# A change to a kernel

A Trainium2 kernel in raw Bass. Each change is traced through the code before it is run; then its result is given, and at the end why.

## The inputs

From the reference program:

~~~python
kernel_name = 'mk_adj_preln_d4_adj_r2_7baa1c'
~~~

The reference program's inputs, by name, type and shape:

~~~text
x: float32 [128, 64, 384]
adj: float32 [128, 64, 64]
L0_gnn_W_left: float32 [2, 384, 384]
L0_gnn_W_right: float32 [2, 384, 384]
L0_gnn_W_lin: float32 [2, 384, 384]
L0_gnn_b_lin: float32 [2, 384]
L0_gnn_ln_a: float32 [2, 384]
L0_gnn_ln_b: float32 [2, 384]
L1_gnn_Wq: float32 [384, 384]
L1_gnn_bq: float32 [384]
L1_gnn_Wk: float32 [384, 384]
L1_gnn_bk: float32 [384]
L1_gnn_Wv: float32 [384, 384]
L1_gnn_bv: float32 [384]
L1_gnn_beta: float32 []
L2_gnn_Wl: float32 [2, 384, 384]
L2_gnn_bl: float32 [2, 384]
L2_gnn_Ws: float32 [2, 384, 384]
L2_gnn_bs: float32 [2, 384]
L2_gnn_Wr: float32 [2, 384, 384]
L2_gnn_br: float32 [2, 384]
L2_gnn_ln_w: float32 [2, 384]
L2_gnn_ln_b: float32 [2, 384]
L3_gnn_Wq: float32 [384, 384]
L3_gnn_Wk: float32 [384, 384]
L3_gnn_Wv: float32 [384, 384]
L3_gnn_bv: float32 [384]
L3_gnn_Wo: float32 [384, 384]
L3_gnn_bo: float32 [384]
~~~

## The kernel

This version passes the check below. Parts that the changes do not touch are left out, as marked.

~~~python
import itertools
from contextlib import ExitStack
import numpy as np
import concourse.bass as bass
from concourse import mybir
F32 = mybir.dt.float32
F32R = mybir.dt.float32r
ALU = mybir.AluOpType
ACT = mybir.ActivationFunctionType
AX = mybir.AxisListType
P = 128
S = 64
H = 384
C = H // P
B = 128
T = 4
GT = T * P
# ... lines 18 to 32 left out
K_ID, K_SIDE, K_TRI = range(3)
PHASES = [
    dict(kind="gnn", mats=(0, 1, 2), wT=2, wN=1, rows=(V_L0B0,), cols=(), norm=None, first=True, second=False),
    dict(kind="gnn", mats=(3, 4, 5), wT=2, wN=1, rows=(V_L0B1, V_L0A1, V_L0N1), cols=(V_L0A0, V_L0N0), norm=True,
         first=False, second=True),
    dict(kind="att1", mats=(7, 6, 8), wT=2, wN=1, rows=(V_BV,), cols=(V_BK, V_BQ), norm=None, first=False,
         second=False),
    dict(kind="gcn", mats=(9, 10, 11), wT=0, wN=3, rows=(V_BL0, V_BS0, V_BR0), cols=(), norm=None, first=True,
         second=False),
    dict(kind="gcn", mats=(12, 13, 14), wT=0, wN=3, rows=(V_BL1, V_BS1, V_BR1, V_G1, V_N1), cols=(V_G0, V_N0),
         norm=True, first=False, second=True),
    dict(kind="att3", mats=(16, 15, 17, 18), wT=2, wN=1, rows=(V_BV3, V_BO3), cols=(), norm=None, first=False,
# ... lines 45 to 47 left out
class Group:
    def __init__(self, turn, p):
        self.turn, self.p = turn, p
    def __add__(self, d):
        return Group(self.turn, self.p + d)
    @property
    def par(self):
        return self.p % 2
    @property
    def index(self):
        return self.turn * 2 + self.p
    @property
    def slot(self):
        return ((self.turn + self.p // 2) % 2) * 2 + self.p % 2
class Steps:
    def __init__(self, sem):
        self.sem, self.per, self.base = sem, 4, LEAD
    def at(self, g, k):
        return g.turn * (2 * self.per) + (g.p * self.per + k + 1 + self.base)
    def next_phase(self):
        self.base += NG * self.per
# ... lines 69 to 77 left out
def graph_layers(nc, x_in, adj, adj_t, w_all, v_all, v_cols, beta, masks, x_mid, z_mid, out):
    x_view = [t.rearrange("(g t p) f -> g p t f", p=P, t=T) for t in (x_in, x_mid, z_mid, out)]
    adjc_view = adj.rearrange("(g t a) q k -> g (a q) t k", t=T, a=2)
    adjt_view = adj_t.rearrange("(g t a) k q -> g (a k) t q", t=T, a=2)
    w_view = w_all.rearrange("m (c p) o -> m p c o", p=P)
    with ExitStack() as ctx:
        def sb(name, shape, dt=F32):
            return ctx.enter_context(nc.sbuf_tensor(name, shape, dt))
        def sem(name):
# ... lines 87 to 93 stand in the diff
        halfs = sb("halfs", [P, 2, T])
        x_ring = sb("x_ring", [P, 4, T, H])
        z_sb = sb("z_sb", [P, T, H])
        def f32r(first, *shape):
# ... lines 98 to 108 stand in the diff
        biasm = sb("biasm", [P, T, S])
        stats = sb("stats", [P, T, 6])
        mv = sb("mv", [P, T, 2])
        ve = sb("ve", [P, T])
        rstd = sb("rstd", [P, T])
        negb = sb("negb", [P, T])
        v_x = sb("v_x", [P, T, 2, PAIRS, 2 * HD + 2])
        ROOM = 17280
        room = sb("room", [P, ROOM])
        psum = ctx.enter_context(nc.psum_tensor("psum", [P, 8, 512], F32))
        pp = [psum[:, b, :] for b in (0, 1)]
        s_bank, tp, ob = psum[:, 2:6, 0:C * S], psum[:, 6, 0:H], psum[:, 7, :]
        at = [0]
        def take(*shape):
            n = int(np.prod(shape))
            view = room[:, at[0]:at[0] + n]
            at[0] += n
            assert at[0] <= ROOM, at[0]
            names = "abcde"[:len(shape)]
            if len(shape) == 1:
                return view
            return view.rearrange(f"p ({' '.join(names)}) -> p {' '.join(names)}",
                                  **dict(zip(names, shape)))
        q_T = take(2, C, GT)
        k_T = take(2, C, GT)
        s_sb = take(2, HEADS, S)
        p_T = take(PAIRS, P)
        o_n = take(2, H)
        mx = take(2, HEADS)
        am = take(2, HEADS)
        sums = take(2, HEADS)
        rinv = take(2, HEADS)
        at[0] = 0
        h_full = take(2, C, GT)
        n_T = take(C, T, 2, 2, S)
        lin = take(2, T, H + 1)
        sides = take(T, 2, S)
        v_sb = take(T, 2, S)
        ut, et = take(T, S), take(T, S)
        d_x = take(T, P)
        y4 = take(T, H)
        bstat4, bmv4 = take(T, 6), take(T, 2)
# ... lines 151 to 157 stand in the diff
        bstat4c, bmv4c = take(T, 6), take(T, 2)
        nmax4 = take(T)
# ... lines 160 to 166 stand in the diff
        boot, mask_in, par_in = sem("boot"), sem("mask_in"), sem("par_in")
        col_in, w_in, w_split = sem("col_in"), sem("w_in"), sem("w_split")
        v_set = sem("v_set")
        blocks_set = sem("blocks_set")
        init_done = sem("init_done")
        A = {n: s.at for n, s in st.items()}
        def done(ins, name):
            return ins.then_inc(st[name].sem, 1)
        def after(eng, name, g, k):
            eng.wait_ge(st[name].sem, A[name](g, k))
        def settle(eng):
            eng.sem_inc(settled, 1)
        def n_parts(ph):
            return ph["wT"] * C + ph["wN"] * T
        def set_per(ph):
# ... lines 182 to 188 stand in the diff
            used += "" if ph["norm"] else "bn ag ve rstd nb z "
# ... lines 190 to 196 stand in the diff
            ld["z_in"].used = bool(ph["norm"])
            ld["adj_in2"].used = kind == "gnn"
            st["pp"].per = n_parts(ph)
            st["evac_n"].per = ph["wN"] * T
            if ph["wT"]:
# ... lines 202 to 207 stand in the diff
            for s in (*st.values(), *ld.values()):
                s.next_phase()
        def reset():
            for s in st.values():
                s.base = LEAD
            for s in ld.values():
                s.base = 1
        def phases():
            reset()
            for n, ph in enumerate(PHASES):
# ... lines 218 to 220 left out
        def enter(eng, n):
            if n and not PHASES[n]["second"]:
                result = st[result_of(PHASES[n - 1])]
                eng.wait_ge(result.sem, result.base)
        def result_of(ph):
            return "z1" if ph["first"] else "xr"
# ... lines 227 to 234 left out
        T_SLOT, N_SLOT, H_SLOT = (0, 1, 2, 3, 4, 5), (6, 10, 11, 12), (7, 8, 9)
# ... lines 236 to 241 left out
        G_SLOT, GH_SLOT = (0, 1, 2, 3, 4, 5, 6, 7, 11, 12, 13, 14), (8, 9, 10)
# ... lines 243 to 248 left out
        def _(sp):
            sp.wait_ge(boot, 1)
            sp.dma_start(x_ring[:, 0], x_view[0][0]).then_inc(ld["x_in"].sem(Group(0, 0)), 16)
            sp.dma_start(mask[:], masks.rearrange("m p f -> p m f")).then_inc(mask_in, 16)
            sp.dma_start(beta_sb[:], beta.to_broadcast([P, 1])).then_inc(mask_in, 16)
            for n, ph in phases():
# ... lines 255 to 258 left out
                def load_x(src, g, index):
                    sp.wait_ge(ld["stored"].sem(g), ld["stored"].at(g + -4))
                    sp.dma_start(x_ring[:, bass.ds(g.slot, 1)].rearrange("p a t f -> p (a t) f"),
                                 src[bass.ds(index, 1)].rearrange("a p t f -> p (a t) f")).then_inc(
                                     ld["x_in"].sem(g), 16)
                def load_z(g, index):
                    after(sp, "th", g + -1, C - 1)
                    sp.dma_start(z_sb[:], zs[bass.ds(index, 1)].rearrange("a p t f -> p (a t) f")).then_inc(
                        ld["z_in"].sem(g), 16)
                def load_adj(ph, g, index):
                    sp.dma_start(adjc[:, g.par], adjc_view[bass.ds(index, 1)].rearrange(
                        "a p t k -> p (a t) k")).then_inc(ld["adj_in"].sem(g), 16)
                    if ph["kind"] == "gnn":
# ... lines 272 to 288 left out
                for i, r in enumerate(ph["rows"]):
                    sp.dma_start(rows[:, i], v_all[r:r + 1, :].to_broadcast([P, H])).then_inc(par_in, 16)
# ... lines 291 to 301 left out
                def body(g, one, two):
# ... lines 303 to 305 left out
                    dst = zs if ph["first"] else xd
# ... lines 307 to 335 left out
        def _(pool):
# ... lines 337 to 344 left out
            for n, ph in phases():
                kind = ph["kind"]
# ... lines 347 to 363 left out
                if kind == "gnn":
                    if ph["first"]:
                        nc.gpsimd.memset(d_x[:], 0.0).then_inc(blocks_set, 1)
                        nc.gpsimd.memset(lin[:, :, :, H:H + 1], 1.0).then_inc(blocks_set, 1)
                        pool.wait_ge(blocks_set, 2)
                    def sides_of(g):
# ... lines 370 to 373 left out
                        side = mask[:, K_SIDE].rearrange("p (s k) -> p s k", k=S)
# ... lines 375 to 389 left out
                            done(nc.gpsimd.tensor_tensor(d_x[r, :, r], et[r], biasc[r, g.par], ALU.mult), "dT")
# ... lines 391 to 393 left out
                        done(nc.gpsimd.tensor_tensor(root4, bmv4[:, :, 1], halfs[:, 0], ALU.pow), "sq")
                    def affine(g, t):
                        after(pool, "z1", g, t)
                        done(nc.gpsimd.tensor_tensor(y4[:, t], y4[:, t], rows[:, 1], ALU.mult), "m1")
                        after(pool, "m1", g, t)
                        done(nc.gpsimd.tensor_tensor(y4[:, t], y4[:, t], rows[:, 2], ALU.add), "m2")
# ... lines 400 to 415 left out
                elif kind.startswith("att"):
                    def shift(g, t):
                        b = t % 2
                        after(pool, "mxr", g, t)
                        if kind == "att3":
                            after(pool, "absr", g, t)
                        done(nc.gpsimd.tensor_tensor(s_sb[:, b], s_sb[:, b],
                                                     mx[:, b].unsqueeze(2).to_broadcast([P, HEADS, S]),
                                                     ALU.subtract), "sub")
                    def weigh(g, t):
                        b = t % 2
                        if kind == "att3":
                            after(pool, "ri", g, t)
                            done(nc.gpsimd.tensor_tensor(s_sb[:, b], s_sb[:, b],
                                                         rinv[:, b].unsqueeze(2).to_broadcast([P, HEADS, S]),
                                                         ALU.mult), "n0")
                    def add_to_x(g, t):
# ... lines 433 to 436 left out
                        if kind == "att1":
                            after(pool, "o", g, t)
                            settle(pool)
                            done(nc.gpsimd.tensor_tensor(x_t, x_t, o_n[:, t % 2], ALU.add), "xr")
                        else:
                            settle(pool)
                            done(nc.gpsimd.tensor_tensor(x_t, x_t, rows[:, 1], ALU.add), "xb")
# ... lines 444 to 455 left out
                        add_to_x(g, 2)
                        if one:
                            weigh(g + 1, 0)
                            shift(g + 1, 1)
                        add_to_x(g, 3)
                    shift(Group(0, 0), 0)
                    shift(Group(0, 0), 1)
# ... lines 463 to 471 stand in the diff
                        after(pool, "tp", G + -1, 0)
                        after(pool, "sm", G + -1, 0)
                        done(nc.gpsimd.tensor_tensor(dm, es, adjc[:, G.par], ALU.mult), "dd")
                        after(pool, "dd", G, 0)
                        after(pool, "ri", G + -1, 0)
                        eye = mask[:, K_TRI, S:2 * S].unsqueeze(1).to_broadcast([P, T, S])
                        done(nc.gpsimd.tensor_tensor(dj, dm, eye, ALU.mult), "dg")
                    def sigma_of(g):
                        after(pool, "vv", g, 0)
                        after(pool, "nbb", g + -1, 0)
                        after(pool, "z1", g + -1, T - 1)
                        done(nc.gpsimd.tensor_tensor(scl4c, vv4, halfs[:, 1], ALU.pow), "sq")
                    def affine(g, t):
                        after(pool, "z1", g, t)
                        done(nc.gpsimd.tensor_tensor(y4c[:, t], y4c[:, t], rows[:, 3], ALU.mult), "m1")
                        after(pool, "m1", g, t)
                        done(nc.gpsimd.tensor_tensor(y4c[:, t], y4c[:, t], rows[:, 4], ALU.add), "m2")
# ... lines 489 to 503 left out
        def _(pe):
            pe.wait_ge(boot, 1)
            pe.wait_ge(mask_in, 32)
            ident = mask[:, K_ID]
            for n, ph in phases():
                kind = ph["kind"]
                nT, nP = ph["wT"] * C, n_parts(ph)
                if kind == "gnn":
                    def turn_next(g, first=False):
# ... lines 513 to 516 left out
                        for c in range(C):
                            if c == 2:
                                after(pe, "relu", g, 0)
                            elif first:
                                if n:
                                    after(pe, "evac_n", g, -1)
                            elif c == 0:
                                after(pe, "evac_t", g + -1, 2 * C - 1)
                            else:
                                after(pe, "evac_n", g + -1, 0)
                            for t in range(T):
                                mm = nc.tensor.transpose(bank_of(g + 1, H_SLOT[c])[:, t * P:(t + 1) * P],
                                                         z_sb[:, t, c * P:(c + 1) * P], ident)
                            done(mm, "th")
                    def part(G, j, first=False, turned=True):
                        if j == 0:
                            after(pe, "lo", G, C - 1)
                        if j < 2:
                            if first:
                                after(pe, "relu", G, 2 - j)
# ... lines 537 to 548 left out
                        dst = bank_of(G, slot_of(j))
                        k = 0
                        for c in range(C):
                            for wpart, hpart in ((w_hi, h_hi2), (w_hi, h_lo2), (w_lo, h_hi2)):
                                if j < 2 * C:
                                    m, oc = divmod(j, C)
                                    mm = nc.tensor.matmul(dst, wpart[m][:, c, oc * P:(oc + 1) * P], hpart[G.par][:, c],
                                                          start=(k == 0), stop=(k == 3 * C - 1))
                                else:
                                    t = j - 2 * C
                                    mm = nc.tensor.matmul(dst[:, 0:H], hpart[G.par][:, c, t * P:(t + 1) * P],
# ... lines 560 to 562 left out
                    def score(G):
                        after(pe, "evac_t", G, 2 * C - 1)
                        after(pe, "mu", G + -1, 0)
                        for t in range(T):
                            for c in range(C):
                                for a in (0, 1):
                                    mm = nc.tensor.matmul(
# ... lines 570 to 573 left out
                    def mix(g, t):
                        if t == 0:
                            after(pe, "dT", g, 1)
                        after(pe, "evac_n", g, t)
                        after(pe, "z1", g + -1, t)
                        done(nc.tensor.matmul(psum[:, 4 + t, 0:H + 1], d_x[:, t], lin[:, g.par, t], start=True, stop=True),
                             "cx")
# ... lines 581 to 595 left out
                    if ph["first"]:
                        pe.wait_ge(blocks_set, 2)
# ... lines 598 to 606 left out
                if kind.startswith("att"):
                    third = kind == "att3"
                    part_slot, h_slot = (A3_SLOT, A3H_SLOT) if third else (A1_SLOT, A1H_SLOT)
                    def turn_next(g, c, first=False):
# ... lines 611 to 623 left out
                        dst = pp[c % 2] if first else bank_of(g + 1, h_slot[c])
                        for t in range(T):
                            mm = nc.tensor.transpose(dst[:, t * P:(t + 1) * P], z_sb[:, t, c * P:(c + 1) * P], ident)
                        done(mm, "th")
                    def part(G, j, first=False, turned=True):
# ... lines 629 to 666 left out
                        dst = bank_of(G, part_slot[j])
                        k = 0
                        for c in range(C):
                            for wpart, hpart in ((w_hi, h_hi2), (w_hi, h_lo2), (w_lo, h_hi2)):
                                if j < 2 * C:
                                    m, oc = divmod(j, C)
                                    mm = nc.tensor.matmul(dst, wpart[m][:, c, oc * P:(oc + 1) * P], hpart[G.par][:, c],
                                                          start=(k == 0), stop=(k == 3 * C - 1))
                                else:
                                    t = j - 2 * C
                                    mm = nc.tensor.matmul(dst[:, 0:H], hpart[G.par][:, c, t * P:(t + 1) * P],
# ... lines 678 to 680 left out
                    def score(g, t):
# ... lines 682 to 684 left out
                        for c in range(C):
                            for a in (0, 1):
                                own = slice(t * P + a * S, t * P + (a + 1) * S)
                                for j in range(HC):
                                    r = slice(j * HD, (j + 1) * HD)
                                    mm = nc.tensor.matmul(psum[a * S:(a + 1) * S, 2 + j, c * S:(c + 1) * S],
# ... lines 691 to 693 left out
                    def turn_p(g, t, half):
# ... lines 695 to 697 left out
                        for i in range(3):
                            u = 2 * (3 * half + i)
                            mm = nc.tensor.transpose(tp[:, i * P:(i + 1) * P],
                                                     s_sb[:, t % 2, u:u + 2].rearrange("p h k -> p (h k)"), ident)
                        done(mm, "tp")
                    def mix(g, t):
                        after(pe, "pt", g, 2 * t + 1)
                        after(pe, "evac_n", g, t)
                        after(pe, "olo" if third else "o", g, t - 1)
                        if third:
                            for c, a, v in itertools.product(range(C), (0, 1), (0, 1)):
                                w = 2 * c + v
                                mm = nc.tensor.matmul(
                                    ob[v * S:(v + 1) * S, c * P + a * S:c * P + (a + 1) * S],
                                    v_x[:, t, a, w, 0:2 * HD], p_T[:, w, a * S:(a + 1) * S],
                                    start=True, stop=True, skip_group_check=True)
                        else:
                            width = 2 * HD + 2
                            for w in range(PAIRS):
                                for a in (0, 1):
                                    own = slice(a * S, (a + 1) * S)
                                    mm = nc.tensor.matmul(ob[own, w * width:(w + 1) * width], p_T[:, w, own],
                                                          v_x[:, t, a, w], start=True, stop=True,
                                                          skip_group_check=True)
                        done(mm, "av")
                    def out(g, t, one, two):
# ... lines 724 to 734 left out
                        dst = bank_of(g + 1, Y_SLOT[t])
                        k = 0
                        for c in range(C):
                            for wpart, opart in ((w_hi, o_hi), (w_hi, o_lo), (w_lo, o_hi)):
                                mm = nc.tensor.matmul(dst[:, 0:H], opart[:, b, c * P:(c + 1) * P],
# ... lines 740 to 742 left out
                    def body(g, one, two):
# ... lines 744 to 765 left out
                        mix(g, 1)
# ... lines 767 to 775 left out
                        mix(g, 2)
# ... lines 777 to 782 left out
                        if third:
                            mix(g, 3)
                            project(9)
                        else:
                            project(9)
                            mix(g, 3)
# ... lines 789 to 808 left out
                else:
                    def turn_next(g, first=False):
# ... lines 811 to 814 left out
                        for c in range(C):
                            if c == 2:
                                after(pe, "relu", g, 0)
                            elif not first:
                                after(pe, "evac_n", g + -1, 6 + c)
                            elif n:
                                after(pe, "evac_n", g, -1)
                            for t in range(T):
                                mm = nc.tensor.transpose(bank_of(g + 1, GH_SLOT[c])[:, t * P:(t + 1) * P],
                                                         z_sb[:, t, c * P:(c + 1) * P], ident)
                            done(mm, "th")
# ... lines 826 to 831 stand in the diff
                            else:
                                after(pe, "evac_n", G + -1, 10 + j)
                        elif j < 8 or j >= 10:
                            after(pe, "evac_n", G, j - 2)
                        elif turned:
                            after(pe, "relu", G + 1, j - 7)
                        else:
                            after(pe, "evac_n", G, 15 - j)
# ... lines 840 to 848 stand in the diff
                    def score(G):
                        after(pe, "relu", G, C - 1)
                        after(pe, "ex", G + -1, T - 1)
                        for t in range(T):
                            for c in range(C):
                                for a in (0, 1):
                                    hh = h_full[:, G.par, c, t * P + a * S:t * P + (a + 1) * S]
                                    mm = nc.tensor.matmul(psum[a * S:(a + 1) * S, 2, t * S:(t + 1) * S], hh, hh,
                                                          start=(c == 0), stop=(c == C - 1))
# ... lines 858 to 882 stand in the diff
                            for j in range(2, 6):
                                part(g + 1, j)
                            turn_d(g + 1)
                            part(g + 1, 6)
                            part(g + 1, 7)
                            if two:
                                turn_next(g + 2)
                            for j in range(8, nP):
# ... lines 891 to 898 stand in the diff
                        part(Group(0, 0), j, first=True)
                    turn_d(Group(0, 0))
                    turn_next(Group(0, 1))
                    pe.wait_ge(w_split, 2 * w_total(n))
                    for j in range(8, nP):
                        part(Group(0, 0), j)
                    sweep(pe, body)
                    continue
        @block.scalar
        def _(act):
            act.wait_ge(boot, 1)
            for n, ph in phases():
                kind = ph["kind"]
                att = kind.startswith("att")
# ... lines 913 to 915 left out
                def normed(g, t):
                    if ph["norm"]:
                        return
                    if t == 0:
                        after(act, "nb", g, 0)
                        after(act, "th", g + -1, C - 1)
                    settle(act)
                    done(nc.scalar.activation(z_sb[:, t], x_ring[:, bass.ds(g.slot, 1), t].rearrange(
                        "p a f -> p (a f)"), ACT.Identity, bias=negb[:, t:t + 1], scale=rstd[:, t:t + 1]), "z")
                def activate(g, c):
                    after(act, "th", g, c)
                    dst = h_full[:, g.par, c]
                    src = bank_of(g + 1, (H_SLOT if kind == "gnn" else GH_SLOT)[c])
                    if ph["norm"]:
                        ins = nc.scalar.activation(dst, src, ACT.Relu, bias=cols[:, 1, c:c + 1],
                                                   scale=cols[:, 0, c:c + 1])
                    else:
                        ins = nc.scalar.activation(dst, src, ACT.Relu)
                    done(ins, "relu")
                if att:
                    third = kind == "att3"
                    def top_h(g, c, first=False):
                        after(act, "th", g, c)
                        src = pp[c % 2] if first else bank_of(g + 1, (A3H_SLOT if third else A1H_SLOT)[c])
                        done(nc.scalar.activation(h_hi2[g.par][:, c], src, ACT.Relu), "hi")
                    def keep_t(G, j):
                        after(act, "pp", G, j)
                        m, c = divmod(j, C)
                        dst = (k_T, q_T)[m][:, G.par, c]
                        src = bank_of(G, (A3_SLOT if third else A1_SLOT)[j])
                        if third:
                            ins = nc.scalar.activation(dst, src, ACT.Identity)
                        else:
                            ins = nc.scalar.activation(dst, src, ACT.Identity, bias=cols[:, m, c:c + 1])
# ... lines 950 to 953 left out
                    def keep_p(g, t, half):
                        after(act, "tp", g, 2 * t + half)
                        after(act, "av", g, t - 1)
                        done(nc.scalar.activation(p_T[:, 3 * half:3 * half + 3].rearrange("p i q -> p (i q)"), tp,
                                                  ACT.Identity), "pt")
                    def keep_o(g, t):
                        if third:
                            after(act, "av", g, t)
                            after(act, "y", g, t - 2)
                            done(nc.scalar.activation(o_hi[:, t % 2], ob[:, 0:H], ACT.Identity), "o")
# ... lines 964 to 1018 left out
                elif kind == "gnn":
                    def keep_n(G, j):
                        after(act, "pp", G, j)
                        side, c = divmod(j, C)
# ... lines 1023 to 1025 left out
                    def exps(G):
                        after(act, "t3", G, 0)
                        after(act, "dT", G + -1, 1)
                        done(nc.scalar.activation(et, ut, ACT.Exp, scale=1.0 / TEMPER), "ex")
                    def scaled(g, t):
                        after(act, "nbb", g, 0)
                        if ph["first"]:
                            dst = x_ring[:, bass.ds(g.slot, 1), t].rearrange("p a f -> p (a f)")
                            settle(act)
                        else:
                            after(act, "xr", g + -1, t)
                            dst = y4[:, t]
                        done(nc.scalar.activation(dst, psum[:, 4 + t, 0:H], ACT.Identity, bias=nscl4[:, t:t + 1],
                                                  scale=scl4[:, t:t + 1]), "z1")
# ... lines 1040 to 1076 left out
                else:
                    def exps(G, t):
                        if t == 0:
                            after(act, "um", G, 0)
                            after(act, "dd", G + -1, 0)
                            after(act, "rp", G + -2, 0)
                        done(nc.scalar.activation(es[:, t], psum[:, 2, t * S:(t + 1) * S], ACT.Exp, scale=1.0 / TEMPER,
                                                  bias=nms4[:, G.par, t:t + 1], accum_out=esum4[:, G.par, t:t + 1]), "ex")
                    def scaled(g, t):
                        after(act, "nbb", g, 0)
                        if ph["first"]:
                            dst = x_ring[:, bass.ds(g.slot, 1), t].rearrange("p a f -> p (a f)")
                            settle(act)
                        else:
                            after(act, "xr", g + -1, t)
# ... lines 1092 to 1099 stand in the diff
                            scaled(g, t)
                        if two:
                            for t in range(T):
                                normed(g + 2, t)
                            for c in range(C):
                                activate(g + 2, c)
                    for t in range(T):
                        normed(Group(0, 0), t)
                    enter(act, n)
                    for c in range(C):
# ... lines 1110 to 1115 stand in the diff
                        activate(Group(0, 1), c)
                    sweep(act, body)
                    continue
        @block.vector
        def _(dve):
            dve.wait_ge(boot, 1)
            dve.wait_ge(mask_in, 32)
            for n, ph in phases():
                kind = ph["kind"]
                att = kind.startswith("att")
                def stats_of(g, *halves):
                    if ph["norm"]:
                        return
                    for half in halves:
                        if half == 0:
                            dve.wait_ge(ld["x_in"].sem(g), ld["x_in"].at(g))
                            after(dve, "ag", g, -1)
                            settle(dve)
                        for t in (2 * half, 2 * half + 1):
                            done(nc.vector.bn_stats(stats[:, t], x_ring[:, bass.ds(g.slot, 1), t].rearrange(
                                "p a f -> p (a f)")), "bn")
                        if half == 1:
                            after(dve, "bn", g, T - 1)
                            after(dve, "nb", g, -1)
                            settle(dve)
# ... lines 1141 to 1145 left out
                def shift_of(g):
# ... lines 1147 to 1150 left out
                    done(nc.vector.scalar_tensor_tensor(out=negb[:], in0=mv[:, :, 0], scalar=-1.0, in1=rstd[:],
                                                        op0=ALU.mult, op1=ALU.mult), "nb")
                def split(g, c):
                    src = h_full[:, g.par, c]
                    after(dve, "relu", g, c)
                    hi, lo = h_hi2[g.par], h_lo2[g.par]
                    done(nc.vector.tensor_copy(hi[:, c], src), "hi")
                    after(dve, "hi", g, c)
                    done(nc.vector.tensor_tensor(lo[:, c], src, hi[:, c].bitcast(F32), ALU.subtract), "lo")
                def keep_nat(g, i):
                    m, t = divmod(i, T)
                    if kind == "gnn":
                        after(dve, "pp", g, 2 * C + i)
                        src = bank_of(g, slot_of(2 * C + i))[:, 0:H]
                        dst = lin[:, g.par, t, 0:H]
                    else:
                        after(dve, "pp", g, i)
                        src = bank_of(g, G_SLOT[i])[:, 0:H]
                        dst = lin3[:, g.par, m, t]
                    done(nc.vector.tensor_tensor(dst, src, rows[:, m], ALU.add), "evac_n")
                def split_w(n, m):
                    k = w_total(n - 1) + m + 1
                    dve.wait_ge(w_in, 16 * k)
                    nc.vector.tensor_copy(w_hi[m][:], w_raw[:]).then_inc(w_split, 1)
                    dve.wait_ge(w_split, 2 * k - 1)
                    nc.vector.tensor_tensor(w_lo[m][:], w_raw[:], w_hi[m][:].bitcast(F32),
# ... lines 1177 to 1185 left out
                if att:
                    scale = SCALE1 if kind == "att1" else SCALE3
                    third = kind == "att3"
                    def low_h(g, c, first=False):
                        after(dve, "hi", g, c)
                        src = pp[c % 2] if first else bank_of(g + 1, (A3H_SLOT if third else A1H_SLOT)[c])
# ... lines 1192 to 1194 left out
                    def keep_v(g, t):
                        after(dve, "pp", g, 2 * C + t)
                        after(dve, "av", g + -1, t)
                        src = bank_of(g, (A3_SLOT if third else A1_SLOT)[2 * C + t])
# ... lines 1199 to 1240 left out
                            done(nc.vector.tensor_reduce(sums[:, b], s_sb[:, b], AX.X, ALU.add), "sm")
# ... lines 1242 to 1263 left out
                    def add_x(g, t):
# ... lines 1265 to 1269 left out
                        src = bank_of(g + 1, Y_SLOT[t])[:, 0:H]
                        done(nc.vector.tensor_tensor(x_t, src, x_t, ALU.add), "xr")
                    def body(g, one, two):
                        def low(c):
# ... lines 1274 to 1338 left out
                elif kind == "gnn":
# ... lines 1340 to 1352 left out
                        done(nc.vector.tensor_scalar(rden4, psum[:, 4:8, H], 1e-10, 1e-3, ALU.add, ALU.mult), "rp")
# ... lines 1354 to 1365 left out
                    def scores_of(G):
                        after(dve, "s", G, 0)
                        after(dve, "aup", G, 1)
                        after(dve, "t3", G + -1, 0)
                        done(nc.vector.tensor_tensor(v_sb.rearrange("p t s k -> p (t s k)"), psum[:, 2, :],
                                                     sides.rearrange("p t s k -> p (t s k)"), ALU.mult), "mu")
                        after(dve, "mu", G, 0)
                        after(dve, "ex", G + -1, 0)
                        done(nc.vector.tensor_tensor(ut, v_sb[:, :, 0], v_sb[:, :, 1], ALU.add), "t3")
                    def add_x(g, t):
# ... lines 1376 to 1378 left out
                        after(dve, "m2", g, t)
                        settle(dve)
                        done(nc.vector.scalar_tensor_tensor(out=x_t, in0=y4[:, t], scalar=0.0, in1=x_t, op0=ALU.max,
                                                            op1=ALU.add), "xr")
                    def body(g, one, two):
# ... lines 1384 to 1402 left out
                        if two:
                            split(g + 2, 0)
                            split(g + 2, 1)
                        if one:
                            keep_nat(g + 1, 1)
                        if two:
                            split(g + 2, 2)
# ... lines 1410 to 1418 left out
                    for c in range(C):
                        split(Group(0, 0), c)
# ... lines 1421 to 1424 left out
                    dve.wait_ge(par_in, par_total(n))
                    keep_nat(Group(0, 0), 0)
                    scores_of(Group(0, 0))
                    for c in range(C):
                        split(Group(0, 1), c)
                    for i in (1, 2, 3):
                        keep_nat(Group(0, 0), i)
# ... lines 1432 to 1445 stand in the diff
                        after(dve, "bs", g, T - 1)
                        after(dve, "nbb", g + -1, 0)
                        after(dve, "vv", g + -1, 0)
                        settle(dve)
                        for t in range(T):
                            done(nc.vector.bn_aggr(bmv4c[:, t], bstat4c[:, t]), "ba")
                        after(dve, "rr", g + -1, 0)
                        done(nc.vector.scalar_tensor_tensor(out=rden4c, in0=esum4[:, g.par], scalar=1e-10,
                                                            in1=dsum4[:, g.par], op0=ALU.mult, op1=ALU.add), "rp")
                        after(dve, "rp", g, 0)
                        done(nc.vector.tensor_tensor(rsq4, rden4c, rden4c, ALU.mult), "rr")
                        after(dve, "rr", g, 0)
                        after(dve, "ba", g, T - 1)
                        after(dve, "sq", g + -1, 0)
                        done(nc.vector.scalar_tensor_tensor(out=vv4, in0=rsq4, scalar=1e-12, in1=bmv4c[:, :, 1],
                                                            op0=ALU.mult, op1=ALU.add), "vv")
                    def scale_of(g):
                        after(dve, "sq", g, 0)
                        after(dve, "z1", g + -1, T - 1)
                        done(nc.vector.scalar_tensor_tensor(out=nscl4c, in0=bmv4c[:, :, 0], scalar=-1.0, in1=scl4c,
                                                            op0=ALU.mult, op1=ALU.mult), "nbb")
                    def top_of(G):
                        after(dve, "s", G, 0)
                        after(dve, "um", G + -1, 0)
                        done(nc.vector.tensor_reduce(nmax4, psum[:, 2, 0:T * S].rearrange("p (t k) -> p t k", k=S), AX.X,
                                                     ALU.max, negate=True), "nm")
                        after(dve, "nm", G, 0)
                        after(dve, "ex", G + -2, T - 1)
                        done(nc.vector.tensor_scalar(nms4[:, G.par], nmax4, 1.0 / TEMPER, None, ALU.mult), "um")
                    def sums_of(G):
                        after(dve, "dd", G, 0)
                        after(dve, "rp", G + -2, 0)
                        done(nc.vector.tensor_reduce(dsum4[:, G.par], dm, AX.X, ALU.add), "sm")
                        after(dve, "dg", G, 0)
                        after(dve, "cc", G + -2, T - 1)
# ... lines 1481 to 1492 stand in the diff
                            dve.wait_ge(ld["x_in"].sem(g), ld["x_in"].at(g))
                        after(dve, "m2", g, t)
                        settle(dve)
                        done(nc.vector.scalar_tensor_tensor(out=x_t, in0=y4c[:, t], scalar=0.0, in1=x_t, op0=ALU.max,
                                                            op1=ALU.add), "xr")
                    def body(g, one, two):
                        def nat(*js):
# ... lines 1500 to 1502 left out
                        def turned(c):
                            if two:
                                split(g + 2, c)
# ... lines 1506 to 1512 left out
                        for t in range(T):
                            gather(g, t)
# ... lines 1515 to 1553 left out
                    for c in range(C):
                        split(Group(0, 0), c)
# ... lines 1556 to 1617 left out
~~~

## The check

Each version is built for the chip and then run in the instruction-level simulator with its race detector on. The run must end, and the outputs must be finite and agree with the reference within bounds. A version can fail by a data race, a semaphore race, a deadlock, NaN or inf, wrong values, a read of memory that it has not written, or a refusal by the build. The simulator fills memory that was never written with NaN and refuses most reads of bytes that still belong to an earlier tile.

## Change 1, to the kernel above

~~~diff
--- before.py
+++ after.py
@@ -87,7 +87,7 @@
             return ctx.enter_context(nc.semaphore(name))
         mask = sb("mask", [P, 3, P])
         w_raw = sb("w_raw", [P, C, H])
-        fast = sb("fast", [P, 8 * C * H + 4 * C * GT + 4 * H], F32R)
+        fast = sb("fast", [P, 8 * C * H + 4 * C * (GT + S) + 4 * H], F32R)
         rows = sb("rows", [P, 5, H])
         cols_all = sb("cols_all", [P, len(COLS), C])
         beta_sb = sb("beta_sb", [P, 1])
@@ -98,11 +98,12 @@
             view = fast[:, first:first + int(np.prod(shape))]
             names = "abcde"[:len(shape)]
             return view.rearrange(f"p ({' '.join(names)}) -> p {' '.join(names)}", **dict(zip(names, shape)))
-        WM, HM = C * H, C * GT
+        WM, HM = C * H, C * (GT + S)
         w_hi = [f32r(m * WM, C, H) for m in range(4)]
         w_lo = [f32r((4 + m) * WM, C, H) for m in range(4)]
-        h_hi2 = [f32r(8 * WM + p * HM, C, GT) for p in (0, 1)]
-        h_lo2 = [f32r(8 * WM + (2 + p) * HM, C, GT) for p in (0, 1)]
+        h_hi9 = [f32r(8 * WM + p * HM, C, GT + S) for p in (0, 1)]
+        h_lo9 = [f32r(8 * WM + (2 + p) * HM, C, GT + S) for p in (0, 1)]
+        h_hi2, h_lo2 = [u[:, :, 0:GT] for u in h_hi9], [u[:, :, 0:GT] for u in h_lo9]
         o_hi, o_lo = (f32r(8 * WM + 4 * HM + p * 2 * H, 2, H) for p in (0, 1))
         adjc = sb("adjc", [P, 2, T, S])
         biasc = sb("biasc", [P, 2, T, S])
@@ -151,7 +152,7 @@
         root4, rden4, den4, scl4, nscl4 = (take(T) for _ in range(5))
         at[0] = 2 * C * GT
         lin3 = take(2, 3, T, H)
-        d_x2 = take(2, T, P)
+        d_x2 = take(2, T, S)
         es, dm, dj = take(T, S), take(T, S), take(T, S)
         c4 = take(T, H)
         y4c = take(T, H)
@@ -160,7 +161,7 @@
         nms4, esum4, dsum4, diag4 = (take(2, T) for _ in range(4))
         rden4c, rsq4, vv4, scl4c, nscl4c = (take(T) for _ in range(5))
         names = ("bn ag ve rstd nb z relu hi lo pp evac_t evac_n s stt mxr absr sub ex sm ri n0 tp pt av o "
-                 "olo y xr xb bm bm2 aup alt t1 t2 t3 um nm dd dg dT dT2 cx cc bs ba rp rr vv sq dn rc nbb z1 m1 m2 m3 th mu").split()
+                 "olo y xr xb bm bm2 aup alt t1 t2 t3 um nm dd dg dT dT2 cx cc bs ba rp rr vv sq dn rc nbb z1 m1 m2 m3 th mu ninth").split()
         st = {n: Steps(sem(f"{n}_done")) for n in names}
         ld = {n: Loads([sem(f"{n}_even"), sem(f"{n}_odd")]) for n in "x_in z_in adj_in adj_in2 stored".split()}
         settled = sem("settled")
@@ -182,7 +183,7 @@
             kind = ph["kind"]
             used = "th hi lo pp evac_n s ex tp " + {
                 "gnn": "relu evac_t aup mu t3 dT cx bs ba rp sq dn rc nbb z1 ",
-                "gcn": "relu um nm dd dg sm ri dT cx cc bs ba rp rr vv sq nbb z1 ",
+                "gcn": "relu ninth um nm dd dg sm ri dT cx cc bs ba rp rr vv sq nbb z1 ",
                 "att1": "evac_t stt mxr sub ri pt av o xr bm bm2 ",
                 "att3": "evac_t stt mxr absr sub sm rc ri n0 pt av o olo y xb xr ",
             }[kind]
@@ -190,7 +191,7 @@
             used += "m1 m2 xr " if ph["second"] else ""
             used = [name for name in used.split() if kind != "gnn" or name != "tp"]
             whole = "ve rstd nb bm bm2 " + {"gnn": "s mu t3 ex rp sq dn rc nbb",
-                                            "gcn": "s nm um dd dg sm ri tp rp rr vv sq nbb"}.get(kind, "")
+                                            "gcn": "ninth s nm um dd dg sm ri tp rp rr vv sq nbb"}.get(kind, "")
             for name, s in st.items():
                 s.per = 0 if name not in used else C if name in ("relu", "hi", "lo", "th") else \
                     1 if name in whole.split() else T
@@ -202,6 +203,8 @@
                 st["evac_t"].per = ph["wT"] * C
             if kind == "gnn":
                 st["aup"].per = st["dT"].per = 2
+            if kind == "gcn":
+                st["dT"].per, st["cx"].per = 3, 2
             if kind.startswith("att"):
                 st["tp"].per = st["pt"].per = 2 * T
         def end_phase():
@@ -463,9 +466,6 @@
                     pool.wait_ge(par_in, par_total(n))
                     weigh(Group(0, 0), 0)
                 else:
-                    if ph["first"]:
-                        nc.gpsimd.memset(d_x2[:], 0.0).then_inc(blocks_set, 1)
-                        pool.wait_ge(blocks_set, 3)
                     def attend(G):
                         pool.wait_ge(ld["adj_in"].sem(G), ld["adj_in"].at(G))
                         after(pool, "ex", G, T - 1)
@@ -826,6 +826,8 @@
                     def part(G, j, first=False, turned=True):
                         if j == 0:
                             after(pe, "lo", G, C - 1)
+                        if j == 3 * T - 1:
+                            after(pe, "ninth", G, 0)
                         if j < 2:
                             if first:
                                 after(pe, "relu", G, 1 + j)
@@ -840,9 +842,10 @@
                         dst = bank_of(G, G_SLOT[j])
                         m, t = divmod(j, T)
                         k = 0
+                        first_row = t * P + (S if m == 2 else 0)
                         for c in range(C):
-                            for wpart, hpart in ((w_hi, h_hi2), (w_hi, h_lo2), (w_lo, h_hi2)):
-                                mm = nc.tensor.matmul(dst[:, 0:H], hpart[G.par][:, c, t * P:(t + 1) * P],
+                            for wpart, hpart in ((w_hi, h_hi9), (w_hi, h_lo9), (w_lo, h_hi9)):
+                                mm = nc.tensor.matmul(dst[:, 0:H], hpart[G.par][:, c, first_row:first_row + P],
                                                       wpart[m][:, c, :], start=(k == 0), stop=(k == 3 * C - 1))
                                 k += 1
                         done(mm, "pp")
@@ -858,25 +861,40 @@
                         done(mm, "s")
                     def turn_d(G):
                         after(pe, "dd", G, 0)
-                        after(pe, "dT", G + -1, T - 1)
+                        after(pe, "dT", G + -1, 2)
                         for t in range(T):
                             for a in (0, 1):
                                 mm = nc.tensor.matmul(psum[a * S:(a + 1) * S, 3, t * S:(t + 1) * S], dm[:, t],
                                                       ident[:, a * S:(a + 1) * S], start=True, stop=True)
                         done(mm, "tp")
-                    def mix(g, t):
-                        if t == 0:
-                            after(pe, "dT", g, T - 1)
-                        after(pe, "evac_n", g, 2 * T + t)
-                        after(pe, "cc", g + -1, t)
-                        nc.tensor.matmul(psum[:, 4 + t, 0:H], d_x2[:, 0, t], lin3[:, g.par, 0, t], start=True, stop=False)
-                        done(nc.tensor.matmul(psum[:, 4 + t, 0:H], d_x2[:, 1, t], lin3[:, g.par, 2, t], start=False,
-                                              stop=True), "cx")
+                    def upper(g, t, a, first):
+                        r = slice(a * S, (a + 1) * S)
+                        return nc.tensor.matmul(psum[r, 4 + t, 0:H], d_x2[r, 0, t], lin3[r, g.par, 0, t], start=first,
+                                                stop=not first, skip_group_check=True)
+                    def lower(g, t, a, first):
+                        r = slice((1 - a) * S, (2 - a) * S)
+                        return nc.tensor.matmul(psum[a * S:(a + 1) * S, 4 + t, 0:H], d_x2[r, 1, t],
+                                                lin3[r, g.par, 2, (t - 1 + a) % T], start=first, stop=not first,
+                                                skip_group_check=True)
+                    def mix(g):
+                        after(pe, "dT", g, 2)
+                        after(pe, "evac_n", g, 3 * T - 1)
+                        after(pe, "cc", g + -1, T - 1)
+                        settle(pe)
+                        for t, u in ((0, 2), (1, 3)):
+                            upper(g, t, 0, True)
+                            upper(g, t, 1, True)
+                            lower(g, u, 0, True)
+                            lower(g, u, 1, True)
+                        for t, u in ((2, 0), (3, 1)):
+                            upper(g, t, 0, False)
+                            upper(g, t, 1, False)
+                            lower(g, u, 0, False)
+                            done(lower(g, u, 1, False), "cx")
                     def body(g, one, two):
                         if one:
                             part(g + 1, 0)
-                        for t in range(T):
-                            mix(g, t)
+                        mix(g)
                         if one:
                             part(g + 1, 1)
                             score(g + 1)
@@ -891,8 +909,6 @@
                                 part(g + 1, j, turned=two)
                     turn_next(Group(0, 0), first=True)
                     enter(pe, n)
-                    if ph["first"]:
-                        pe.wait_ge(blocks_set, 3)
                     score(Group(0, 0))
                     for j in range(8):
                         pe.wait_ge(w_split, 2 * (w_total(n - 1) + j // T + 1))
@@ -1092,8 +1108,14 @@
                             dst = y4c[:, t]
                         done(nc.scalar.activation(dst, c4[:, t], ACT.Identity, bias=nscl4c[:, t:t + 1],
                                                   scale=scl4c[:, t:t + 1]), "z1")
+                    def ninth_graph(G):
+                        after(act, "lo", G, C - 1)
+                        nc.scalar.activation(h_hi9[G.par][:, :, GT:], h_hi9[G.par][:, :, 0:S].bitcast(F32), ACT.Identity)
+                        done(nc.scalar.activation(h_lo9[G.par][:, :, GT:], h_lo9[G.par][:, :, 0:S].bitcast(F32),
+                                                  ACT.Identity), "ninth")
                     def body(g, one, two):
                         if one:
+                            ninth_graph(g + 1)
                             for t in range(T):
                                 exps(g + 1, t)
                         for t in range(T):
@@ -1110,6 +1132,7 @@
                         activate(Group(0, 0), c)
                     for t in range(T):
                         exps(Group(0, 0), t)
+                    ninth_graph(Group(0, 0))
                     for t in range(T):
                         normed(Group(0, 1), t)
                     for c in range(C):
@@ -1432,14 +1455,15 @@
                     sweep(dve, body)
                     continue
                 else:
-                    def gather(g, t):
-                        after(dve, "cx", g, t)
+                    def gather(g, k):
+                        t = (0, 2, 1, 3)[k]
+                        after(dve, "cx", g, k // 2)
                         after(dve, "z1", g + -1, t)
                         done(nc.vector.scalar_tensor_tensor(out=c4[:, t], in0=lin3[:, g.par, 1, t],
                                                             scalar=diag4[:, g.par, t:t + 1], in1=psum[:, 4 + t, 0:H],
                                                             op0=ALU.mult, op1=ALU.add), "cc")
-                        after(dve, "cc", g, t)
-                        if t == 0:
+                        after(dve, "cc", g, k)
+                        if k == 0:
                             after(dve, "ba", g + -1, T - 1)
                         done(nc.vector.bn_stats(bstat4c[:, t], c4[:, t]), "bs")
                     def variance(g):
@@ -1481,12 +1505,15 @@
                         done(nc.vector.tensor_reduce(diag4[:, G.par], dj, AX.X, ALU.add), "ri")
                     def keep_d(G, side):
                         after(dve, "tp", G, 0)
-                        half = (mask[:, K_TRI, 0:S], mask[:, K_SIDE, S:2 * S])[side]
-                        for a in (0, 1):
-                            r = slice(a * S, (a + 1) * S)
-                            done(nc.vector.tensor_tensor(
-                                d_x2[r, side, :, r], psum[r, 3, 0:T * S].rearrange("p (t k) -> p t k", k=S),
-                                half[r].unsqueeze(1).to_broadcast([S, T, S]), ALU.mult), "dT")
+                        d_T = psum[:, 3, 0:T * S].rearrange("p (t k) -> p t k", k=S)
+                        if side == 0:
+                            done(nc.vector.tensor_tensor(d_x2[:, 0], d_T, mask[:, K_TRI, 0:S].unsqueeze(1).to_broadcast(
+                                [P, T, S]), ALU.mult), "dT")
+                            return
+                        below = mask[:, K_SIDE, S:2 * S].unsqueeze(1).to_broadcast([P, T, S])
+                        top, low = slice(0, S), slice(S, 2 * S)
+                        for src, dst in ((top, low), (low, top)):
+                            done(nc.vector.tensor_tensor(d_x2[dst, 1], d_T[src], below[src], ALU.mult), "dT")
                     def add_x(g, t):
                         x_t = x_ring[:, bass.ds(g.slot, 1), t].rearrange("p a f -> p (a f)")
                         if t == 0:
~~~

### Trace

1. The diff, in order.
   - `fast` grows by 4\*C\*S = 768 elements. `h_hi9`/`h_lo9` are [P, C, 576], and `h_hi2`/`h_lo2` become their first 512 columns.
   - `d_x2` shrinks from (2,T,P) to (2,T,S), so later `room` offsets move down by 512.
   - Semaphore `ninth` appears, with per 1 in gcn. gcn `dT` per becomes 3 and `cx` per 2.
   - The Pool memset of `d_x2` and both waits for `blocks_set` 3 go.
   - PE `part` reads rows shifted by S for m == 2, and j = 11 waits for `ninth`.
   - `turn_d` waits for dT index 2. `mix` becomes sixteen K=64 matmuls into banks 4 to 7.
   - ACT gains `ninth_graph`, in the prologue and in the body.
   - DVE `gather` takes tiles 0,2,1,3. `keep_d` writes side 0 whole and side 1 with its halves swapped.

2. Space. `fast` goes from 16896 to 17664 elements (+3072 B). The visible sum is mask 1536 + w_raw 4608 + fast 70656 + rows 7680 + x_ring 24576 + z_sb 6144 + adjc/biasc/biasm 5120 + room 69120 + v_x. With three pairs per `turn_p` half, PAIRS is 6 and HD 32, so v_x is 12672 B. The total is about 202.1 kB plus small tensors, against about 212,800 B. Only little ones (`cols_all`, `halfs`, stats) are missing. About 10 kB remain.
   In `room`, 12288 + 512 + 768 + 3072 plus under 100 stays below 17280.

3. Is the view arithmetic right? HM = 3\*576 = 1728. The last `h_lo9` ends at 8\*WM + 4\*HM, where `o_hi` starts. `o_lo` ends at +4\*H, the buffer's end. `h_hi2[par][:, c]` is still 512 contiguous elements, so the printed gnn and att users see the same shape.

4. Which graph lands where? For m = 2, t = 0, `first_row` = 64: rows 64..191, graphs 1 and 2. For t = 3 it is 448..575: graph 7, then columns 512..575.
   `ninth_graph` fills those from `[:, :, 0:S]`, which is graph 0. So lin3[2][t] has graph 2t+1 on partitions 0..63 and graph (2t+2)%8 on 64..127.
   `lower(t=0,a=0)` reads partitions 64..127 of tile (0-1)%4 = 3: graph 0, correct. `lower(2,0)` reads tile 1 high: graph 4, correct. `lower(3,1)` reads tile 3 low: graph 7, correct. The bias `rows[:, m]` is broadcast over partitions, so the shift does not disturb it.

5. Does `d_x2` match? `turn_d` puts graph a's transposed matrix on partitions a\*64. `keep_d` side 1 moves top to low and low to top, and `lower` for a = 0 reads `d_x2[64:128, 1, t]`, graph a = 0. The mask uses `below[src]`, the values the old code used for that graph. Side 0 keeps `K_TRI` on its own partitions.
   Every byte of `d_x2` is written: side 0 by one instruction, side 1 by two. With no off-diagonal zeros read any more, the removed memset leaves nothing unwritten. Both `blocks_set` 3 waits left with it; the gnn waits need only 2, which its own memsets give.

6. Operand rules in `keep_d`. There is one PSUM and one SBUF input at the same start, and on side 1 the output is in another quadrant. By the Trainium skill's page on VectorE this makes the instruction held, since inputs and output have separate start quadrants. The hang condition needs two SBUF tensor inputs, which is absent here.
   ACT reads the F32 bitcast and writes F32R in disjoint columns. Copies of already rounded values stay equal.

7. Counts. `keep_d(G,0)` gives one dT and `keep_d(G,1)` two, so 3. `after(pe,"dT",g,2)` is the third. For g = -1 the target is LEAD, met at start.
   `mix` gives cx twice. The first follows banks 6 and 4, the second banks 7 and 5. `gather` k = 0,1 take t = 0,2 after cx index 0; k = 2,3 take t = 1,3 after index 1. That matches. `cc` is waited for as count k, right in the new order. `bs` is used only as T-1.
   WAR on c4[t]: z1 of g-1 at index t still names the ACT read of c4[t].

8. Accumulation bits. Bank 4: `upper(0,0)` and `upper(0,1)` start in quadrants 0-1 and 2-3; later `lower(0,·,False)` adds. Bank 6: `lower(2,·)` starts, `upper(2,·,False)` adds. Banks 5 and 7 are alike. Each start touches only its own half's quadrants, so no start clears another group's bits.

9. Could two row tiles meet in one bank × quadrant? The Trainium skill's PSUM page names this as a collision. `lower(2,0)` (rows 64.., bank 6, low half) is the third matmul and `upper(2,0)` (rows 0..) the ninth. The seventh, `lower(3,0)`, uses the same array tile as the third, and matmuls start in order, so the third has streamed before the ninth starts. The other low-half pairs, 1/11, 5/15 and 7/13, are at least as far apart. Neighbours such as `upper(0,0)` and `upper(0,1)` share bank 4 with different row tiles but different quadrants; measurement there allows it, while AWS's wording is stricter. Some risk from the detector remains.

10. `ninth` ordering. PE part(G,11) waits for it. Its first activation has no increment, while the second one does. ScalarE is a strict FIFO, which the skill says of its queue, so the second's completion is taken to cover the first. That inference carries some risk.
    WAR: ninth(g+1) overwrites columns last read by part(g-1,11). It waits for lo(g+1), which follows relu(g+1) and th(g+1), and PE issues th(g+1) after part(g-1,11); matmuls complete in order.
    `split(g+1)` overwrites what ninth(g-1) read, yet waits for relu(g+1), behind ninth(g-1) on ACT.

11. Cycle? ACT body(g) now waits for lo(g+1,2) before `exps(g+1)`. Those exps already need score(g+1), and PE issues that after part(g+1,0), which waits for the same lo. No new cycle forms. In the prologue lo(0) is likewise needed by score's successors, and comes from `split(Group(0,0))`, ahead of the splits of group 1.
    `mix` waiting for evac_n index 11 at once: `gather` calls stand in one loop, so no `keep_nat` of g sits between them.

12. WAR on `d_x2` and `lin3`. keep_d(g+1) waits for tp(g+1), which PE issues after mix(g), so the reads are done. keep_nat(g+1) writes the parity of g-1, and DVE's gather(g-1) had waited for both cx. DVE body lines 1515 to 1553 are left out; a wait there on cx or dT with an old index could not be seen.

13. Weighing: no fault is found. The riskiest new access is part(G,11) reading columns 512..575, closed by `after(pe, "ninth", G, 0)`. Next is the row-tile sharing of banks, closed by the interleaved order. The forecast is a pass, the detector's view of row tiles being the main doubt.

Verdict before the run: it passes the check (chance of passing: 77 in 100).

### Result

The version failed with a data race.

~~~text
PsumBankConflict: PSUM bank conflict (core 0): PE WRITE(psum) and the earlier PE WRITE(psum) both use PSUM bank 6, partitions 0-31, and nothing orders them: the earlier instruction is PE instruction #8656 and engine PE is only synchronized with PE instructions through #8644. PSUM collision: two Tensor Engine matmuls from different row tiles (stationary operands at SBUF partitions 64 and 0, tiling mode 64x64) write the same PSUM bank quadrant (partitions 0-63 and 0-63) without ordering. The PE array runs different row tiles of one tiling mode concurrently; on trn2 this is NRT error 1004 (PSUM_COLLISION) at 4 or more fp32 columns per matmul and silently wrong sums at 1-2 columns.
Prior Instruction I-5193 :  PE Matmult out=[dt.float32@psum_set+3072:[[4096, 64], [1, 384]]] in=[dt.float32@room_set+1112448:[[17280, 64], [1, 384]], dt.float32@room_set+1118592:[[17280, 64], [1, 64]]] start_tensor_calc=True stop_tensor_calc=False tile_size=(64, 64) tile_position=(64, 0) 
Current Instruction I-5199 :  PE Matmult out=[dt.float32@psum_set+3072:[[4096, 64], [1, 384]]] in=[dt.float32@room_set+3840:[[17280, 64], [1, 384]], dt.float32@room_set+12416:[[17280, 64], [1, 64]]] start_tensor_calc=False stop_tensor_calc=True tile_size=(64, 64) tile_position=(0, 0) 
~~~

## Trying a fix

Step 9 weighed this pair and wrongly took issue order as enough. The prior I-5193, tile position (64, 0), start set, is `lower(2,0)`, the third matmul of `mix`: its stationary offset 1118592 is partition 64 plus 12672, `d_x2[1, 2]`. The current I-5199, tile position (0, 0), start clear, is `upper(2,0)`, the ninth, with 12416, `d_x2[0, 2]`. Both write bank 6, partitions 0-63. PE is synchronized only through #8644, before #8656. The swapped halves of `lower` put every sum on two row tiles, so banks 4, 5 and 7, and the upper partitions, have the same slip. A repair must make PE wait for completion of all eight starting matmuls before any adding one. One increment on the eighth, waited for between the two loops, covers all eight pairs; a separate semaphore leaves the counts of `cx` alone.

~~~diff
--- before.py
+++ after.py
@@ -162,5 +162,5 @@
         rden4c, rsq4, vv4, scl4c, nscl4c = (take(T) for _ in range(5))
         names = ("bn ag ve rstd nb z relu hi lo pp evac_t evac_n s stt mxr absr sub ex sm ri n0 tp pt av o "
-                 "olo y xr xb bm bm2 aup alt t1 t2 t3 um nm dd dg dT dT2 cx cc bs ba rp rr vv sq dn rc nbb z1 m1 m2 m3 th mu ninth").split()
+                 "olo y xr xb bm bm2 aup alt t1 t2 t3 um nm dd dg dT dT2 cx cc bs ba rp rr vv sq dn rc nbb z1 m1 m2 m3 th mu ninth half").split()
         st = {n: Steps(sem(f"{n}_done")) for n in names}
         ld = {n: Loads([sem(f"{n}_even"), sem(f"{n}_odd")]) for n in "x_in z_in adj_in adj_in2 stored".split()}
@@ -184,5 +184,5 @@
             used = "th hi lo pp evac_n s ex tp " + {
                 "gnn": "relu evac_t aup mu t3 dT cx bs ba rp sq dn rc nbb z1 ",
-                "gcn": "relu ninth um nm dd dg sm ri dT cx cc bs ba rp rr vv sq nbb z1 ",
+                "gcn": "relu ninth half um nm dd dg sm ri dT cx cc bs ba rp rr vv sq nbb z1 ",
                 "att1": "evac_t stt mxr sub ri pt av o xr bm bm2 ",
                 "att3": "evac_t stt mxr absr sub sm rc ri n0 pt av o olo y xb xr ",
@@ -192,5 +192,5 @@
             used = [name for name in used.split() if kind != "gnn" or name != "tp"]
             whole = "ve rstd nb bm bm2 " + {"gnn": "s mu t3 ex rp sq dn rc nbb",
-                                            "gcn": "ninth s nm um dd dg sm ri tp rp rr vv sq nbb"}.get(kind, "")
+                                            "gcn": "ninth half s nm um dd dg sm ri tp rp rr vv sq nbb"}.get(kind, "")
             for name, s in st.items():
                 s.per = 0 if name not in used else C if name in ("relu", "hi", "lo", "th") else \
@@ -886,5 +886,7 @@
                             upper(g, t, 1, True)
                             lower(g, u, 0, True)
-                            lower(g, u, 1, True)
+                            mm = lower(g, u, 1, True)
+                        done(mm, "half")
+                        after(pe, "half", g, 0)
                         for t, u in ((2, 0), (3, 1)):
                             upper(g, t, 0, False)
~~~

Matmuls complete in program order, so the eighth's increment stands for all eight; within each loop a bank quadrant is written only once. `half` has per 1 in gcn and 0 elsewhere, and `mix` increments it once per group, so its target is right in every phase. PE waits only on its own earlier work, so no cycle arises. The remaining risk is a second fault further on, in `ninth_graph` for later groups or in left-out waits. Chance of passing: 83 in 100.

The patched version passed the check.

The run confirms the cause and the patch, which is a real completion wait; the patched version was not run on a chip. It orders more than needed: "all eight starting matmuls before any adding one" is not a must, since an adding matmul needs only the starting one of its own bank and quadrant. Given up is the overlap of the adding matmuls into banks 4 and 6 with the starting ones into 5 and 7.

## Why change 1 failed

The Trainium skill's PSUM page leaves it to software to keep different row tiles out of one bank at the same time. The earlier `mix` was safe because its K=128 matmuls filled one row tile. Harm on a chip is unclear: unordered concurrent row tiles do collide, but the seventh matmul reuses the third's array tile and starts before the ninth, so actual overlap at this distance is not settled.

The trace in hindsight. Step 9 put a timing argument in place of a synchronization. That the seventh starts on the third's array tile says at most that the third has streamed, not that its PSUM writes have drained, and one matmul's drain overlaps the next. The diff shows sixteen matmuls whose only waits stand before the first, so the missing wait was visible. Step 13 then counted "the interleaved order" as what closes the risk.

Step 9 also says that measurement allows different row tiles in different quadrants of one bank. The page's clean runs on different quadrants are of two different engines, so they do not show this for two row tiles. The checker accepts such neighbours as `upper(0,0)` and `upper(0,1)`, which stay unordered in the patched version. The vendor's wording on the page covers the whole bank, so the pass does not settle these neighbours for a chip.

Step 8 is right about the bits, but it settles accumulation only, not the collision. Step 7's counts hold, but its target for g = -1 is the phase's `base`, which `next_phase` has raised above `LEAD` for the earlier phases; the counts of those phases meet it. Step 6 gives a wrong reason for "held": an instruction's input and output start quadrants are compared with those of earlier Vector instructions, not with each other. Its conclusion that no hang arises stands, since `keep_d` has only one SBUF tensor input. The unsignalled first activation of step 10 stays in the patched version, and no message objects to it.

To carry over. When matmuls run on different row tiles of one tiling mode, as where a K=128 accumulation is split into K=64 matmuls on partitions 0 and 64, look for a completion wait between any two that write the same PSUM bank and quadrant from different row tiles. Distance in the TensorE queue does not replace that wait.
